# A change to a kernel

A Trainium2 kernel in raw Bass. Each change is traced through the code before it is run; then its result is given, and at the end why.

## The inputs

From the reference program:

~~~python
kernel_name = 'mk_macaron_d1_jaxref_r4_59a0f5'
~~~

The reference program's inputs, by name, type and shape:

~~~text
L0_attn_x: float32 [8, 1024, 256]
L0_attn_W: float32 [256, 256]
L0_attn_k_norm_w: float32 [16]
L0_attn_o_norm_w: float32 [256]
L0_attn_o_norm_b: float32 [256]
L0_attn_eta_raw: float32 [16]
L0_attn_lam_logit: float32 [16]
L0_ffn_wf: float32 [256, 256]
L0_ffn_uf: float32 [256, 256]
L0_ffn_bf: float32 [256]
L0_ffn_wi: float32 [256, 256]
L0_ffn_ui: float32 [256, 256]
L0_ffn_bi: float32 [256]
L0_ffn_wc: float32 [256, 256]
L0_ffn_uc: float32 [256, 256]
L0_ffn_bc: float32 [256]
L0_ffn_wo: float32 [256, 256]
L0_ffn_uo: float32 [256, 256]
L0_ffn_bo: float32 [256]
L0_ffn_in_c: float32 [256]
~~~

## The kernel

This version passes the check below. Parts that the changes do not touch are left out, as marked.

~~~python
from contextlib import ExitStack
import concourse.bass as bass
from concourse import mybir
F32 = mybir.dt.float32
I32 = mybir.dt.int32
ALU = mybir.AluOpType
ACT = mybir.ActivationFunctionType
AX = mybir.AxisListType
P = 128
B, L, D, H = 8, 1024, 256, 16
HD = D // H
KT = D // P
NB = L // P
C = 16
Q = 4
SETS = 4
LS = P // SETS
CHUNKS = L // 32
# ... lines 19 to 21 left out
WF, WI, WC, WO, WS, UF, UI, UC, UO = range(9)
class Link:
    def __init__(self, eng, sem, base):
        self.eng, self.sem, self.at = eng, sem, base
# ... lines 26 to 31 left out
    def wait_pos(self):
        wait_pos(self.eng, self.sem, self.at)
RSQRT_OPS = 11
LN_OPS = RSQRT_OPS + 1
# ... lines 36 to 51 left out
    def __init__(self, stats, unread, name, sem):
        self.neg_mean, self.var, self.total = stats[:, 0, :], stats[:, 1, :], stats[:, 2, :]
        self.x, self.a, self.rs, self.nm = (stats[:, k, :] for k in range(3, 7))
        self.unread = unread
        self.summed, self.spread, self.means = (sem(f"{name}_{k}") for k in ("summed", "spread", "means"))
        self.found, self.applied = sem(f"{name}_found"), sem(f"{name}_applied")
        self.bn_done = sem(f"{name}_bn_done")
# ... lines 59 to 75 left out
    def coefficients(self, dve, n, ops=range(LN_OPS)):
# ... lines 77 to 85 left out
    def stats_bn(self, dve, n, src, stats):
        link = Link(dve, self.bn_done, 16 * n)
        for b in range(8):
            link(dve.bn_stats(stats[:, b, 0:6], src[:, b, :]))
# ... lines 90 to 101 left out
    def apply(self, act, n, dst, src, tiles):
        act.wait_ge(self.found, (n + 1) * LN_OPS)
        for b in tiles:
            act.activation(dst[:, b, :], src[:, b, :], ACT.Identity, bias=self.nm[:, b:b + 1],
                           scale=self.rs[:, b:b + 1]).then_inc(self.applied, 1)
class Block:
    def __init__(self, n):
        self.n, self.p = n, n % 2
        self.real = 0 <= n < NB
        self.reuses = n >= 2
        self.landed = 16 * (n // 2 + 1)
    def ahead(self, d):
        return Block(self.n + d)
def wait_pos(eng, sem, value):
    if value > 0:
        eng.wait_ge(sem, value)
class Bank:
    def __init__(self, k, ps, sem):
        self.ps, self.full, self.read = ps, sem(f"bank{k}_full"), sem(f"bank{k}_read")
PERIOD = {0: [(2, "g23"), (1, "ln2")],
# ... lines 122 to 124 left out
          4: [(2, "tt"), (1, "v23"), (2, "ta0"), (1, "keys")],
          5: [(2, "ta1")],
# ... lines 127 to 151 stand in the diff
            put(banks[k % len(banks)], *key)
            turn[banks] = k + 1
    def pairs(banks, *keys):
        for key in keys:
            for par in range(2):
# ... lines 157 to 197 stand in the diff
        def sb(name, shape):
            return ctx.enter_context(nc.sbuf_tensor(name, shape, F32))[:]
        def sem(name):
            return ctx.enter_context(nc.semaphore(name))
# ... lines 202 to 207 stand in the diff
        wt = sb("wt", [P, 9, KT, D])
        colv = sb("colv", [P, 4, KT])
        rowv = sb("rowv", [P, 4, D])
# ... lines 211 to 228 left out
        rms = sb("rms", [P, P])
        BD = B * D
        io = sb("ffn_rows", [P, 4 * BD])
        def rows_of(k):
            return io[:, k * BD:(k + 1) * BD].rearrange("p (b d) -> p b d", b=B)
        def cols_of(v):
            return v.rearrange("p (k b c) -> p k b c", k=KT, b=B)
        xn, xt = rows_of(0), [rows_of(2), rows_of(3)]
        xn_flat = io[:, 0:BD]
# ... lines 238 to 240 left out
        ig = sb("ig", [P, D])
        cterm = sb("cterm", [P, D])
# ... lines 243 to 249 stand in the diff
        zbd = sb("zbd", [P, LS, SETS * HD])
        es = [sb(f"e{k}", [P, LS * HD]) for k in range(2)]
        key_rows = sb("key_rows", [P, BD])
        kv = [sb(f"kv{k}", [P, P * 2 * HD]) for k in range(2)]
        kg_rows = sb("kg_rows", [P, 2 * BD])
        key_cols = sb("key_cols", [P, BD])
        key_half = sb("key_half", [P, BD])
# ... lines 257 to 269 stand in the diff
            eng.wait_ge(bank[k].full, o + 1)
            return bank[k]
        def emptied(eng, *key):
            k, o = FILL[key]
            eng.wait_ge(bank[k].read, o + 1)
        def by_turns(name):
            return [sem(f"{name}{p}") for p in range(2)]
        x_in = by_turns("p1_x_in")
        GATES = [(w, u, j * D + m * P, m) for w, u, j in ((WF, UF, 0), (WI, UI, 1)) for m in range(KT)]
        CAND = [(WC, UC, m * P, m) for m in range(KT)]
        XMM = [(0, w, col, m, k) for w, _, col, m in GATES for k in range(KT)] + \
              [(1, w, col, m, k) for w, _, col, m in CAND for k in range(KT)]
        CMM = [(0, u, col, m, k) for _, u, col, m in GATES for k in range(KT)] + \
# ... lines 283 to 297 stand in the diff
                    pe.wait_ge(self.ln.applied, 8 * b.n + 4 * r + 4)
                    dst = refill(pe, self.fr, b.n, j)
                    for e in range(4):
                        mm = pe.transpose(dst.ps[:, e * P:(e + 1) * P], xn[:, 4 * r + e, k * P:(k + 1) * P], ident)
                    mm.then_inc(dst.full, 1)
            def act_front(self, act, b, fills):
                for j in fills:
                    r, k = j // 2, j % 2
                    if j == 0:
                        wait_pos(act, self.h_full, 4 * (b.n + 1 - len(self.xnT)))
                    src = filled(act, self.fr, b.n, j)
                    act.copy(self.xnT[b.n % len(self.xnT)][:, k, 4 * r:4 * r + 4, :],
                             src.ps.rearrange("p (r c) -> p r c", r=4)).then_inc(src.read, 1)
            def act_apply(self, act, b, tiles):
                if b.n > 0:
# ... lines 313 to 320 stand in the diff
                        break
                    g, w, col, m, k = (XMM + CMM)[x]
                    if x == 0:
                        if t == 0:
# ... lines 325 to 331 stand in the diff
                        wait_pos(pe, self.g_read, 8 * b.n + t - turns + 1)
                    if x == NX:
                        pe.wait_ge(self.c_done, 8 * b.n + t)
                    rhs = self.xnT[b.n % len(self.xnT)][:, k, t, :] if x < NX else cst[:, k * P:(k + 1) * P]
                    mm = pe.matmul(banks[g][:, col:col + P], wt[:, w, k, m * P:(m + 1) * P], rhs,
                                   start=(x in (0, FI)), stop=(k == KT - 1 and (t == 0 or x >= NX)),
                                   skip_group_check=True)
                    last = x + (NX if t == 0 else 0)
                    if last in (NX + FI - 1, 2 * NX - 1):
# ... lines 341 to 347 stand in the diff
                    wait_pos(act, self.c_done, 8 * b.n + t - 1)
                    for g in range(2):
# ... lines 350 to 360 left out
            def dve_step(self, dve, b, t, parts=(0, 1)):
# ... lines 362 to 372 left out
                if 1 in parts:
                    dve.wait_ge(self.g_read, 8 * b.n + t + 1)
                    dve.tensor_tensor(ig, gates[q][:, 1, :], gates[q][:, 2, :], ALU.mult).then_inc(self.products, 1)
                    dve.wait_ge(self.products, 2 * (8 * b.n + t + 1))
                    dve.tensor_tensor(cst, fc, ig, ALU.add).then_inc(self.c_done, 1)
            def pe_cterm(self, pe, b):
                pe.wait_ge(self.c_done, 8 * b.n + 8)
                dst = refill(pe, self.ct, b.n)
                for k in range(KT):
                    mm = pe.matmul(dst.ps[:, 0:D], cst[:, k * P:(k + 1) * P], wt[:, UO, k, :],
                                   start=(k == 0), stop=(k == KT - 1))
                mm.then_inc(dst.full, 1)
# ... lines 385 to 397 stand in the diff
                src = filled(dve, self.ct, b.n)
                wait_pos(dve, self.h_read, 5 * b.n)
                dve.tensor_tensor(cterm, src.ps[:, 0:D], rowv[:, 0, :], ALU.add).then_inc(src.read, 1)
            def dve_h(self, dve, b, j):
# ... lines 402 to 408 stand in the diff
                h = self.hs[j % len(self.hs)]
                act.activation(h, h, ACT.Tanh).then_inc(self.h_act, 1)
            def dve_x(self, dve, b, j):
                dve.wait_ge(self.h_act, 4 * b.n + j + 1)
# ... lines 413 to 419 stand in the diff
        sq_done, ms_done, key_done, halves, g_half, solved = (
            sem(f"p1_{k}") for k in ("sq_done", "ms_done", "key_done", "halves", "g_half", "solved"))
        KEY_OPS = 3
        MS_OPS = 1 + RSQRT_OPS + 2
        SOLVE = 2 + 2 * (C - 2)
# ... lines 425 to 431 left out
        inv4 = inv.rearrange("p (n j i) -> p n j i", j=C, i=C)
        def by_head(v):
# ... lines 434 to 441 stand in the diff
            return v[:, 8 * gh:8 * gh + 8, 2 * pp + par, :, :]
        def fills_of(name):
            return (0, 1) if name.endswith("01") else (2, 3)
        def prep_dve(dve, n, name):
            b = Block(n)
            link = Link(dve, ms_done, n * MS_OPS)
            if name == "ln2":
                dve.wait_ge(ff.x_done, 4 * (n + 1))
# ... lines 450 to 575 left out
        def xs_of(f, par):
            kh = f % 2
# ... lines 578 to 584 stand in the diff
                    dve.tensor_tensor(inv.rearrange("p (n j i) -> p i n j", j=C, i=C)[:, 4 * j:4 * j + 4, :, :],
                                      src.ps.rearrange("p (i n j) -> p i n j", i=4, j=C),
                                      mt.rearrange("p j i -> p i j")[:, 4 * j:4 * j + 4, :].unsqueeze(2).to_broadcast([P, 4, 8, C]),
                                      ALU.mult).then_inc(src.read, 1)
                link = Link(dve, solved, base)
                emptied(dve, "gt", n, 2)
                emptied(dve, "gt", n, 3)
# ... lines 592 to 601 stand in the diff
                v = prod[:, 0:8 * m * w].rearrange("p (n j i) -> p n j i", n=8, i=w)
# ... lines 603 to 607 left out
            if name == "tt":
                for j in (1, 3):
# ... lines 610 to 612 left out
                    ins.then_inc(src.read, 1)
# ... lines 614 to 618 left out
        def solve_act(act, n, name):
# ... lines 620 to 634 left out
        def solve_pe(pe, n, name, parts=(0, 1)):
# ... lines 636 to 679 left out
        LAST = Block(NB - 1)
        def blocks(count):
            return [Block(i) for i in range(count)]
        def pieces(eng, b, t, prep, solve):
            for behind, name in PERIOD[t]:
                if 0 <= b.n - behind < NB:
                    prep(eng, b.n - behind, name)
                    solve(eng, b.n - behind, name)
        def store_x1(sp, b):
            sp.wait_ge(ff.x_done, 4 * (b.n + 1))
            sp.dma_start(x1_d[b.n], xt[b.p]).then_inc(x_out[b.p], 16)
        def store_kg(sp, b):
            sp.wait_ge(key_done, KEY_OPS * b.n + 2)
            sp.dma_start(kg_d[b.n], kg_rows).then_inc(kg_out, 16)
        def store_alpha(sp, b):
            emptied(sp, "al", b.n)
            sp.dma_start(alpha_d[b.n], alpha[:, 2, :]).then_inc(alpha_out, 16)
        def store_xs(sp, b, qp):
            for f in (2 * qp, 2 * qp + 1):
                for par in range(2):
                    emptied(sp, "ta", b.n, f, par)
# ... lines 701 to 707 stand in the diff
                    if prep.ahead(2).real:
# ... lines 709 to 718 stand in the diff
                    store_kg(sp, prep)
                if solve.real:
# ... lines 721 to 727 stand in the diff
                        tables_dve(dve, t)
                    if t == 0 and b.ahead(-1).real:
# ... lines 730 to 741 left out
                ff.dve_x(dve, b, 1)
                ff.dve_h(dve, b, 3)
# ... lines 744 to 750 stand in the diff
                    if split:
                        solve_pe(pe, b.n - 2, f"ta{t - 4}", (0,))
# ... lines 753 to 773 left out
        def act_norm(act, b, tiles):
            if tiles[0] == 0:
# ... lines 776 to 782 stand in the diff
                        for j in (2, 3):
# ... lines 784 to 794 left out
                if b.ahead(1).real:
# ... lines 796 to 824 stand in the diff
            sp.wait_ge(xs_stored, 16 * (j // 2 + 1))
            sp.dma_start(xsb[:, 2 * C * LS * a:2 * C * LS * a + C * LS], xs_d[j][:, C * LS * a:C * LS * (a + 1)]).then_inc(xs_in[a], 16)
        def load_kg(sp, s):
            j, a = divmod(s, 2)
            n, q = j // Q, j % Q
            wait_pos(sp, kte_full, s - 1)
            sp.wait_ge(kg_out, 16 * (n + 1))
            tok = 32 * q + C * a
            for g in range(Q):
                sp.dma_start(kgb[32 * g + C * a:32 * g + C * a + C, a, :],
                             kg_d[n][tok:tok + C, 8 * P * g:8 * P * (g + 1)]).then_inc(kg_in[a], 16)
# ... lines 836 to 842 stand in the diff
            for kk in range(8):
                for g in range(Q):
                    k = 8 * g + kk
                    mm = pe.matmul(E_BANK[32 * g:32 * g + 32, 64 * kk:64 * kk + 64], xs_cols[:, k, C * a:C * a + 2 * C], zbd[:, k, :],
                                   start=True, stop=True, skip_group_check=True)
            mm.then_inc(ks_full, 1)
        def hop_update_pe(pe, s):
# ... lines 850 to 858 stand in the diff
                for g in range(Q):
                    k = 8 * g + kk
                    mm = pe.matmul(S_BANKS[:, k, :], kgb[32 * g:32 * g + 32, a, P * kk:P * kk + P], es[a][32 * g:32 * g + 32, 64 * kk:64 * kk + 64],
                                   start=True, stop=True, skip_group_check=True)
            mm.then_inc(kte_full, 1)
        def hop_act(act, s):
            j, a = divmod(s, 2)
            act.wait_ge(ks_full, s + 1)
            wait_pos(act, aligned[a], 16 * Q * j)
            act.copy(es[a], E_BANK).then_inc(e_done, 1)
# ... lines 869 to 875 stand in the diff
            act.wait_ge(kte_full, s + 1)
# ... lines 877 to 883 stand in the diff
                if c not in by_act(s):
                    dve.tensor_copy(state_of(zbd, c), state_of(S_BANKS, c)).then_inc(z_done, 1)
        def hop_sp(sp, s):
# ... lines 887 to 1096 stand in the diff
                                                  ("w_in", "v_in", "id_zero", "ident", "vec", "act", "uc"))
# ... lines 1098 to 1263 left out
~~~

## The check

Each version is built for the chip and then run in the instruction-level simulator with its race detector on. The run must end, and the outputs must be finite and agree with the reference within bounds. A version can fail by a data race, a semaphore race, a deadlock, NaN or inf, wrong values, a read of memory that it has not written, or a refusal by the build. The simulator fills memory that was never written with NaN and refuses most reads of bytes that still belong to an earlier tile.

## Change 1, to the kernel above

~~~diff
--- before.py
+++ after.py
@@ -127,25 +127,25 @@
           6: [(2, "ta2"), (1, "kt"), (1, "km0")],
           7: [(2, "ta3")],
           8: [(1, "g01"), (1, "km1")]}
-Y, Z = NB - 2, NB - 1
-TAIL = [[(Y, "g23"), (Z, "ln2")],
-        [(Y, "gt"), (Y, "inv1"), (Z, "apply")],
-        [(Y, "al"), (Z, "lt"), (Y, "inv2")],
-        [(Z, "v01"), (Y, "inv3"), (Z, "rms")],
-        [(Y, "tt"), (Z, "v23"), (Y, "ta0"), (Z, "keys")],
-        [(Y, "ta1"), (Y, "ta2")],
-        [(Z, "kt"), (Z, "km0"), (Y, "ta3")],
-        [(Z, "g01"), (Z, "km1"), (Z, "g23")],
-        [(Z, "gt"), (Z, "inv1"), (Z, "inv2")],
-        [(Z, "al"), (Z, "inv3")],
-        [(Z, "tt"), (Z, "ta0")],
-        [(Z, "ta1"), (Z, "ta2")],
-        [(Z, "ta3")]]
+HOPS = 2 * CHUNKS
+TILE = 8
+SOLO = 6
+JOIN = TILE * SOLO
+FIRST_HOP = JOIN + 1
+SECOND = TILE * NB
+AT_POST = TILE
+END = SECOND + TILE * NB + 3
+def hop_at(i):
+    s = i - FIRST_HOP
+    return s if 0 <= s < HOPS else None
 def fill_table():
-    table, counts, turn = {}, [0] * 8, {}
+    table, counts, turn, behind_hop, ahead_of_hop = {}, [0] * 8, {}, {}, {}
+    last_hop = None
     def put(bank, *key):
         table[key] = (bank, counts[bank])
         counts[bank] += 1
+        if bank >= 4:
+            behind_hop[key] = last_hop
     def singles(banks, *keys):
         for key in keys:
             k = turn.get(banks, 0)
@@ -157,41 +157,48 @@
                 put(banks[par], *key, par)
     def four(name, n, js=range(4)):
         return [(name, n, j) for j in js]
-    def piece(name, n, one, two):
+    def piece(name, n):
         if not 0 <= n < NB:
             return
         if name in ("gt", "tt", "lt", "kt"):
-            singles(one, *four(name, n))
+            singles((4, 5), *four(name, n))
         elif name == "al":
-            singles(one, ("al", n))
+            singles((4, 5), ("al", n))
         elif name in ("v01", "v23"):
-            singles(one, *four("v", n, (0, 1) if name == "v01" else (2, 3)))
+            singles((4, 5), *four("v", n, (0, 1) if name == "v01" else (2, 3)))
         elif name in ("g01", "g23"):
-            pairs(two, *four("g", n, (0, 1) if name == "g01" else (2, 3)))
+            pairs((6, 7), *four("g", n, (0, 1) if name == "g01" else (2, 3)))
         elif name in ("ta0", "ta1", "ta2", "ta3"):
-            pairs(two, ("ta", n, int(name[2])))
+            pairs((6, 7), ("ta", n, int(name[2])))
     singles((4, 5), *four("fr1", 0))
-    for b in range(NB):
+    for b in range(SOLO):
         for t in range(9):
             if (b, t) == (0, 4):
                 singles((4, 5), ("tab", 0))
             for behind, name in PERIOD[t]:
-                piece(name, b - behind, (4, 5), (6, 7))
+                piece(name, b - behind)
         singles((4, 5), ("ct1", b))
-        if b + 1 < NB:
-            singles((4, 5), *four("fr1", b + 1))
-    early = list(counts)
-    for s in range(len(TAIL)):
-        for n, name in TAIL[s]:
-            piece(name, n, (2,), (0, 1))
-    for n in range(NB + 1):
-        if n < NB:
-            singles((2,), *four("fr2", n, (0, 1)))
-        if n:
-            singles((2,), ("ct2", n - 1))
-        if n < NB:
+        singles((4, 5), *four("fr1", b + 1))
+    for i in range(JOIN, END):
+        b, t = divmod(i, TILE)
+        n = b - NB
+        if t == 0 and b == NB - 1:
+            singles((4, 5), *four("fr1", b))
+        if t == 0 and n == 0:
+            singles((4, 5), *four("fr2", n))
+        if t == 0 and 0 < n < NB:
             singles((2,), *four("fr2", n, (2, 3)))
-    return table, early, counts
+        if hop_at(i) is not None:
+            last_hop = hop_at(i)
+            ahead_of_hop[last_hop] = list(counts)
+        for behind, name in PERIOD[t] + (PERIOD[TILE] if t == TILE - 1 else []):
+            piece(name, b - behind)
+        if t == TILE - 1:
+            if 0 < n + 1 < NB:
+                singles((2,), *four("fr2", n + 1, (0, 1)))
+            if n < NB:
+                singles((2,), ("ct1", b) if n < 0 else ("ct2", n))
+    return table, behind_hop, ahead_of_hop
 def build(nc, x, weights, cols, rows, lanes, out):
     ctx = ExitStack()
     with ctx:
@@ -202,6 +209,7 @@
         x1_d = nc.dram_tensor("x1_scratch", (NB, P, B, D), F32).ap()
         xs_d = nc.dram_tensor("xs_scratch", (CHUNKS, P, LS * 32), F32).ap()
         kg_d = nc.dram_tensor("kg_scratch", (NB, P, 2 * P * HD), F32).ap()
+        e_d = nc.dram_tensor("e_scratch", (2, P, P * HD), F32).ap()
         alpha_d = nc.dram_tensor("alpha_scratch", (NB, P, P), F32).ap()
         x_v = x.rearrange("b (n p) d -> n p b d", p=P)
         out_v = out.rearrange("b (n p) d -> n p b d", p=P)
@@ -243,7 +251,7 @@
         hs_all = sb("hs", [P, 4 * D])
         r_lam, r_g, rms_x, rms_a = (hs_all[:, 2 * D + k * P:2 * D + (k + 1) * P] for k in range(4))
         hs = [hs_all[:, 2 * D * j:2 * D * (j + 1)].rearrange("p (e d) -> p e d", e=2) for j in range(2)]
-        stats_buf = [sb(f"ln_stats{k}", [P, 7, B]) for k in range(2)]
+        stats_buf = [sb(f"ln_stats{k}", [P, 7, B]) for k in range(4)]
         bn_buf = [sb(f"ln_bn{k}", [P, B, 8]) for k in range(3)]
         xsb = sb("xsb", [P, 3 * C * LS])
         kgb = sb("kgb", [P, 2, SETS * 8 * 2 * HD])
@@ -257,13 +265,17 @@
         inv_cols = sb("inv_cols", [P, 2 * BD])
         xs_out = sb("xs_out", [P, BD])
         inv = sb("inv", [P, P * C])
+        prod = sb("prod", [P, 8 * 56])
         psum = ctx.enter_context(nc.psum_tensor("ps", [P, 8 * 512], F32))[:]
         ps = [psum[:, 512 * k:512 * k + 512] for k in range(8)]
         bank = [Bank(k, ps[k], sem) for k in range(8)]
-        FILL, EARLY, _ = fill_table()
+        FILL, BEHIND_HOP, AHEAD_OF_HOP = fill_table()
+        z_done = sem("p2_z_done")
         def refill(pe, *key):
             k, o = FILL[key]
             wait_pos(pe, bank[k].read, o)
+            if BEHIND_HOP.get(key) is not None:
+                pe.wait_ge(z_done, SETS * (BEHIND_HOP[key] + 1))
             return bank[k]
         def filled(eng, *key):
             k, o = FILL[key]
@@ -283,15 +295,23 @@
               [(1, u, col, m, k) for _, u, col, m in CAND for k in range(KT)]
         NX, FI = len(XMM), len(GATES) * KT
         class Ffn:
-            def __init__(self, tag, fr, ct, hs, fi_b, g_b, h_b, freed, xnT):
+            def __init__(self, tag, fr, ct, hs, solo, stats, xnT):
                 self.fr, self.ct, self.hs = fr, ct, hs
-                self.fi_b, self.g_b, self.h_b, self.freed, self.xnT = fi_b, g_b, h_b, freed, xnT
-                self.ln = LayerNorm(stats_buf[0], xn[:, 0:4, :], f"{tag}_ln", sem)
+                self.solo, self.xnT = solo, xnT
+                self.ln = LayerNorm(stats, xn[:, 0:4, :], f"{tag}_ln", sem)
                 self.fi_full, self.fi_read = sem(f"{tag}_fi_full"), sem(f"{tag}_fi_read")
                 self.g_full, self.g_read = sem(f"{tag}_g_full"), sem(f"{tag}_g_read")
                 self.products, self.c_done = sem(f"{tag}_fc_ig"), sem(f"{tag}_c_done")
                 self.h_full = sem(f"{tag}_h_full")
                 self.h_read, self.h_act, self.x_done = sem(f"{tag}_h_read"), sem(f"{tag}_h_act"), sem(f"{tag}_x_done")
+            def fi_b(self, b):
+                return [ps[0], ps[1]] if b.n < self.solo else [ps[0]]
+            def g_b(self, b):
+                return [ps[2], ps[3]] if b.n < self.solo else [ps[1]]
+            def h_b(self, b):
+                return [ps[0], ps[2], ps[1], ps[3]] if b.n < self.solo else [ps[0], ps[1], ps[0], ps[1]]
+            def freed(self, b, t):
+                return (3, 5)[t] if b.n < self.solo else 5
             def pe_front(self, pe, b, fills):
                 for j in fills:
                     r, k = j // 2, j % 2
@@ -313,8 +333,9 @@
                     filled(act, self.fr, b.n - 1, 3)
                 self.ln.apply(act, b.n, xn, xt[b.p], tiles)
             def pe_step(self, pe, b, t, lo=0, hi=2 * NX):
-                turns = len(self.fi_b)
-                banks = (self.fi_b[t % turns], self.g_b[t % turns])
+                fi_b, g_b = self.fi_b(b), self.g_b(b)
+                turns = len(fi_b)
+                banks = (fi_b[t % turns], g_b[t % turns])
                 full = (self.fi_full, self.g_full)
                 for x in range(lo, hi):
                     if t == 0 and x >= NX:
@@ -325,7 +346,7 @@
                             emptied(pe, self.fr, b.n, 2)
                             emptied(pe, self.fr, b.n, 3)
                         if t < turns:
-                            wait_pos(pe, self.h_read, 5 * (b.n - 1) + self.freed[t])
+                            wait_pos(pe, self.h_read, 5 * (b.n - 1) + self.freed(b, t))
                         else:
                             pe.wait_ge(self.fi_read, 8 * b.n + t - turns + 1)
                     if x == FI and t > 0:
@@ -341,7 +362,8 @@
                         mm.then_inc(full[g], 1)
             def act_step(self, act, b, t, parts=(0, 1)):
                 q = t % 2
-                fi, gb = self.fi_b[t % len(self.fi_b)], self.g_b[t % len(self.g_b)]
+                fi_b, g_b = self.fi_b(b), self.g_b(b)
+                fi, gb = fi_b[t % len(fi_b)], g_b[t % len(g_b)]
                 bias = bias0 if t == 0 else colv
                 if 0 in parts:
                     act.wait_ge(self.fi_full, 8 * b.n + t + 1)
@@ -385,13 +407,14 @@
             def pe_h(self, pe, b, j):
                 if j == 0:
                     pe.wait_ge(self.fi_read, 8 * b.n + 8)
-                if self.h_b[j] is self.g_b[-1]:
+                h_b = self.h_b(b)
+                if h_b[j] is self.g_b(b)[-1]:
                     pe.wait_ge(self.g_read, 8 * b.n + 8)
-                if j >= 2 and self.h_b[j] is self.h_b[j - 2]:
+                if j >= 2 and h_b[j] is h_b[j - 2]:
                     pe.wait_ge(self.h_read, 5 * b.n + j)
                 for e in range(2):
                     for k in range(KT):
-                        mm = pe.matmul(self.h_b[j][:, e * D:(e + 1) * D], self.xnT[b.n % len(self.xnT)][:, k, 2 * j + e, :], wt[:, WO, k, :],
+                        mm = pe.matmul(h_b[j][:, e * D:(e + 1) * D], self.xnT[b.n % len(self.xnT)][:, k, 2 * j + e, :], wt[:, WO, k, :],
                                        start=(e == 0 and k == 0), stop=(k == KT - 1), skip_group_check=True)
                 mm.then_inc(self.h_full, 1)
             def dve_cterm(self, dve, b):
@@ -402,7 +425,7 @@
                 dve.wait_ge(self.h_full, 4 * b.n + j + 1)
                 emptied(dve, self.ct, b.n)
                 wait_pos(dve, self.x_done, 4 * b.n + j + 1 - len(self.hs))
-                dve.tensor_tensor(self.hs[j % len(self.hs)], self.h_b[j].rearrange("p (e d) -> p e d", e=2),
+                dve.tensor_tensor(self.hs[j % len(self.hs)], self.h_b(b)[j].rearrange("p (e d) -> p e d", e=2),
                                   cterm.unsqueeze(1).to_broadcast([P, 2, D]), ALU.add).then_inc(self.h_read, 2 if j == 0 else 1)
             def act_h(self, act, b, j):
                 act.wait_ge(self.h_read, 5 * b.n + j + 2)
@@ -413,7 +436,7 @@
                 v = xt[b.p][:, 2 * j:2 * j + 2, :]
                 dve.scalar_tensor_tensor(out=v, in0=self.hs[j % len(self.hs)], scalar=0.5, in1=v,
                                          op0=ALU.mult, op1=ALU.add).then_inc(self.x_done, 1)
-        ff = Ffn("f1", "fr1", "ct1", hs, ps[0:2], ps[2:4], [ps[0], ps[2], ps[1], ps[3]], (3, 5), [cols_of(io[:, BD:2 * BD])])
+        ff = Ffn("f1", "fr1", "ct1", hs, SOLO, stats_buf[0], [cols_of(io[:, BD:2 * BD])])
         x_out = by_turns("p1_x_out")
         kg_out, xs_stored, alpha_out = sem("p1_kg_out"), sem("p1_xs_stored"), sem("p1_alpha_out")
         ln2 = LayerNorm(stats_buf[1], None, "p1_ln2", sem)
@@ -434,8 +457,6 @@
             return v.rearrange("p (g d) -> p g d", d=HD)
         def kv_of(n):
             return kv[n % 2].rearrange("p (l w) -> p l w", w=2 * HD)
-        def prod_of(n):
-            return xn_flat[:, 4 * D:4 * D + 8 * 56] if n + 2 < NB else hs_all[:, 0:8 * 56]
         def gram_of(f, par):
             gh, pp = f // 2, f % 2
             v = gram.rearrange("p (g r e) i -> p g r e i", r=4, e=2)
@@ -578,7 +599,6 @@
             return xs_rows[:, par, 16 * kh:16 * kh + 16, :]
         def solve_dve(dve, n, name):
             base = n * SOLVE
-            prod = prod_of(n)
             if name == "gt":
                 for j in range(4):
                     src = filled(dve, "gt", n, j)
@@ -592,10 +612,6 @@
                 link(dve.tensor_scalar(alpha_l.rearrange("p (n i) -> p n i", i=C), diagonal(inv4), sc[:, 3:4], 1.0, ALU.mult, ALU.add))
                 link.wait()
                 link(dve.memset(diagonal(inv4), 1.0))
-                if n + 2 < NB:
-                    filled(dve, "fr1", n + 2, 3)
-                else:
-                    dve.wait_ge(ff.x_done, 4 * NB)
             for m in INV.get(name, ()):
                 link = Link(dve, solved, base + 2 + 2 * (C - 2 - m))
                 w = C - 1 - m
@@ -701,7 +717,7 @@
             at = Q * b.n + 2 * qp
             sp.dma_start(xs_d[at:at + 2].rearrange("r p f -> p r f"), xs_out.rearrange("p (r f) -> p r f", r=2)).then_inc(xs_stored, 16)
         def first_sp(sp):
-            for b in blocks(NB):
+            for b in blocks(SOLO):
                 prep, solve = b.ahead(-1), b.ahead(-2)
                 if prep.real:
                     store_x1(sp, prep)
@@ -709,10 +725,6 @@
                         sp.wait_ge(ln2.applied, 8 * (prep.n + 1))
                         sp.wait_ge(x_out[prep.p], prep.landed)
                         sp.dma_start(xt[prep.p], x_v[prep.n + 2]).then_inc(x_in[prep.p], 16)
-                    if b.n == NB - 1:
-                        for s in range(2):
-                            load_xs(sp, s)
-                            load_kg(sp, s)
                 if solve.real:
                     store_alpha(sp, solve)
                 if prep.real:
@@ -721,7 +733,7 @@
                     for qp in range(2):
                         store_xs(sp, solve, qp)
         def first_dve(dve):
-            for b in blocks(NB):
+            for b in blocks(SOLO):
                 for t in range(8):
                     ff.dve_step(dve, b, t)
                     if b.n == 0:
@@ -744,7 +756,7 @@
                 if b.n > 0:
                     prep_dve(dve, b.n - 1, "km1")
         def first_pe(pe):
-            for b in blocks(NB):
+            for b in blocks(SOLO):
                 for t in range(8):
                     split = t in (5, 6, 7) and b.n >= 2
                     ff.pe_step(pe, b, t, 0, NX)
@@ -776,7 +788,7 @@
                 act.wait_ge(x_in[b.p], b.landed)
             ff.ln.sums(act, b.n, xt[b.p], tiles)
         def first_act(act):
-            for b in blocks(NB):
+            for b in blocks(SOLO):
                 for t in range(8):
                     ff.act_step(act, b, t)
                     if t == 0 and b.ahead(-1).real:
@@ -796,29 +808,18 @@
                     ff.act_front(act, b.ahead(1), range(4))
         late = kv[0]
         fg = Ffn("f2", "fr2", "ct2", hs + [late[:, BD + k * 512:BD + (k + 1) * 512].rearrange("p (e d) -> p e d", e=2) for k in range(2)],
-                 [ps[0]], [ps[1]], [ps[0], ps[1], ps[0], ps[1]], (5,), [cols_of(io[:, BD:2 * BD]), cols_of(late[:, 0:BD])])
-        ln3 = LayerNorm(stats_buf[1], None, "p2_ln", sem)
+                 0, stats_buf[2], [cols_of(io[:, BD:2 * BD]), cols_of(late[:, 0:BD])])
+        ln3 = LayerNorm(stats_buf[3], None, "p2_ln", sem)
         E_BANK = ps[3]
         S_BANKS = psum[:, 4 * 512:8 * 512].rearrange("p (k w) -> p k w", w=SETS * HD)
-        HOPS = 2 * CHUNKS
-        TILE = 8
-        AT_POST = 8
-        AT_FFN = AT_POST + 6
         POST_OPS = 3 * B
-        END = TILE * NB + AT_FFN + 3
-        ks_full, e_done, kte_full, z_done = (sem(f"p2_{k}") for k in ("ks_full", "e_done", "kte_full", "z_done"))
+        ks_full, e_done, kte_full = (sem(f"p2_{k}") for k in ("ks_full", "e_done", "kte_full"))
         aligned = by_turns("p2_aligned")
-        y_done, post_done = sem("p2_y_done"), sem("p2_post_done")
+        y_in, y_done, post_done = sem("p2_y_in"), sem("p2_y_done"), sem("p2_post_done")
         xs_in, kg_in = by_turns("p2_xs_in"), by_turns("p2_kg_in")
         alpha_in = by_turns("p2_alpha_in")
         x1_in, o_out = by_turns("p2_x1_in"), by_turns("p2_out")
-        ytok = key_half
-        yb = ytok.rearrange("p (b d) -> p b d", b=B)
         xs_cols = xsb.rearrange("p (t k) -> p k t", k=LS)
-        def e_of_tile(n):
-            if n == 0:
-                return xn_flat
-            return kg_rows[:, 0:BD] if n % 2 == 1 else key_cols
         def load_xs(sp, s):
             j, a = divmod(s, 2)
             wait_pos(sp, ks_full, s - 1)
@@ -836,7 +837,7 @@
         def hop_states_pe(pe, s):
             j, a = divmod(s, 2)
             if s == 0:
-                pe.wait_ge(ff.h_read, 5 * NB)
+                pe.wait_ge(ff.h_read, 5 * SOLO)
             wait_pos(pe, z_done, SETS * s)
             wait_pos(pe, e_done, s)
             pe.wait_ge(xs_in[a], 16 * (j + 1))
@@ -850,9 +851,8 @@
             j, a = divmod(s, 2)
             if s == HOPS - 1:
                 return
-            if s == 0:
-                for k in range(4, 8):
-                    pe.wait_ge(bank[k].read, EARLY[k])
+            for k in range(4, 8):
+                wait_pos(pe, bank[k].read, AHEAD_OF_HOP[s][k])
             pe.wait_ge(e_done, s + 1)
             pe.wait_ge(kg_in[a], 64 * (j + 1))
             for kk in range(8):
@@ -869,7 +869,7 @@
         def state_of(v, c):
             return v[32 * c:32 * c + HD, :, HD * c:HD * c + HD]
         def by_act(s):
-            return range(0 if s < len(TAIL) else 2, SETS)
+            return range(0 if s + FIRST_HOP < SECOND + 2 * TILE else 2, SETS)
         def state_act(act, s):
             if s == HOPS - 1:
                 return
@@ -877,7 +877,7 @@
             for c in by_act(s):
                 act.copy(state_of(zbd, c), state_of(S_BANKS, c)).then_inc(z_done, 1)
         def state_dve(dve, s):
-            if s == HOPS - 1 or s < len(TAIL):
+            if s == HOPS - 1 or len(by_act(s)) == SETS:
                 return
             dve.wait_ge(kte_full, s + 1)
             for c in range(SETS):
@@ -887,210 +887,239 @@
             j, a = divmod(s, 2)
             n, q = j // Q, j % Q
             if q == 0 and a == 0:
-                if n == 0:
-                    filled(sp, "fr1", NB - 1, 3)
-                    sp.wait_ge(solved, SOLVE * (NB - 2))
-                elif n == 1:
-                    sp.wait_ge(kg_out, 16 * NB)
-                elif n == 2:
-                    filled(sp, "g", NB - 1, 3, 0)
-                    filled(sp, "g", NB - 1, 3, 1)
-                if n >= 2:
-                    sp.wait_ge(y_done, 2 * (n - 1))
+                wait_pos(sp, y_in, 16 * (n - 1))
             sp.wait_ge(e_done, s + 1)
             for g in range(Q):
                 tok = slice(32 * q + C * a, 32 * q + C * a + C)
-                sp.dma_start(e_of_tile(n)[tok, 4 * P * g:4 * P * (g + 1)],
+                sp.dma_start(e_d[n % 2, tok, 4 * P * g:4 * P * (g + 1)],
                              es[a][32 * g + C * a:32 * g + C * a + C, :]).then_inc(aligned[a], 16)
-        def post_of(s):
-            n, u = divmod(s - AT_POST, TILE)
-            return (Block(n), u) if s >= AT_POST and n < NB else (None, None)
-        def post_dve(dve, s):
-            b, u = post_of(s)
+        def post_of(i):
+            n, u = divmod(i - FIRST_HOP - AT_POST, TILE)
+            return (Block(n), u) if 0 <= n < NB else (None, None)
+        def post_dve(dve, i):
+            b, u = post_of(i)
             if b is None:
                 return
             n = b.n
-            if u == 0:
-                for a in range(2):
-                    dve.wait_ge(aligned[a], 16 * Q * Q * (n + 1))
+            if u == 1:
+                dve.wait_ge(y_in, 16 * (n + 1))
                 dve.wait_ge(alpha_in[b.p], b.landed)
-                if n == 0:
-                    filled(dve, "g", NB - 1, 3, 0)
-                    filled(dve, "g", NB - 1, 3, 1)
-                wait_pos(dve, post_done, POST_OPS * n)
                 for half in range(2):
                     lane = slice(64 * half, 64 * half + 64)
-                    dve.tensor_tensor(by_head(ytok)[:, lane, :], by_head(e_of_tile(n))[:, lane, :],
+                    dve.tensor_tensor(by_head(xn_flat)[:, lane, :], by_head(xn_flat)[:, lane, :],
                                       alpha[:, b.p, lane].unsqueeze(2).to_broadcast([P, 64, HD]), ALU.mult).then_inc(y_done, 1)
                 dve.wait_ge(y_done, 2 * (n + 1))
-                ln3.stats_bn(dve, n, yb, bn_buf[1])
-            elif u == 1:
+                ln3.stats_bn(dve, n, xn, bn_buf[1])
+            elif u == 2:
                 ln3.coefficients_bn(dve, n, bn_buf[1])
-            elif u == 4:
+            elif u == 5:
                 dve.wait_ge(post_done, POST_OPS * (n + 1))
                 fg.ln.stats_bn(dve, n, xt[b.p], bn_buf[2])
                 fg.ln.coefficients_bn(dve, n, bn_buf[2])
-        def post_act(act, s, half):
-            b, u = post_of(s)
+        def post_act(act, i, half):
+            b, u = post_of(i)
             if b is None:
                 return
-            if u == 2:
-                ln3.apply(act, b.n, yb, yb, range(4 * half, 4 * half + 4))
-            elif u == 5:
-                if b.n == 0 and half == 0:
-                    act.wait_ge(y_done, 2)
-                fg.act_apply(act, b, range(4 * half, 4 * half + 4))
-        def post_pool(pool, s):
-            b, u = post_of(s)
+            tiles = range(4 * half, 4 * half + 4)
+            if u == 3:
+                ln3.apply(act, b.n, xn, xn, tiles)
+            elif u == 6:
+                fg.ln.apply(act, b.n, xn, xt[b.p], tiles)
+        def post_pool(pool, i):
+            b, u = post_of(i)
             if b is None:
                 return
             n, p = b.n, b.p
             if u == 2:
                 pool.wait_ge(x1_in[p], b.landed)
                 for r in range(8):
+                    pool.tensor_tensor(xt[p][:, r, :], xt[p][:, r, :], rowv[:, 2, :], ALU.add).then_inc(post_done, 1)
+            if u == 3:
+                for r in range(8):
                     pool.wait_ge(ln3.applied, 8 * n + r + 1)
-                    pool.tensor_tensor(yb[:, r, :], yb[:, r, :], rowv[:, 1, :], ALU.mult).then_inc(post_done, 1)
-                    pool.tensor_tensor(xt[p][:, r, :], xt[p][:, r, :], rowv[:, 2, :], ALU.add).then_inc(post_done, 1)
-                    pool.wait_ge(post_done, POST_OPS * n + 3 * r + 2)
-                    pool.tensor_tensor(xt[p][:, r, :], xt[p][:, r, :], yb[:, r, :], ALU.add).then_inc(post_done, 1)
-        def step_of(s):
-            n, t = divmod(s - AT_FFN, TILE)
-            return (Block(n), t) if s >= AT_FFN and n < NB else (None, None)
-        def ending(s):
-            n, t = divmod(s - AT_FFN, TILE)
-            return Block(n - 1) if t == 0 and 1 <= n <= NB else None
-        def starting(s):
-            b, u = post_of(s)
-            return b if u == 5 else None
+                    pool.tensor_tensor(xn[:, r, :], xn[:, r, :], rowv[:, 1, :], ALU.mult).then_inc(post_done, 1)
+                    pool.wait_ge(post_done, POST_OPS * n + 8 + 2 * r + 1)
+                    pool.tensor_tensor(xt[p][:, r, :], xt[p][:, r, :], xn[:, r, :], ALU.add).then_inc(post_done, 1)
+        def step_of(i):
+            b, t = divmod(i, TILE)
+            if b < NB:
+                return ff, Block(b), t
+            return (fg, Block(b - NB), t) if b < 2 * NB else (None, None, t)
+        def ending(i):
+            b, t = divmod(i, TILE)
+            if t != 0 or i == JOIN or b > 2 * NB:
+                return None, None
+            return (ff, Block(b - 1)) if b <= NB else (fg, Block(b - 1 - NB))
+        def starting(i):
+            n, t = divmod(i + 1 - SECOND, TILE)
+            return Block(n) if t == 0 and 0 < n < NB else None
+        def period_of(i):
+            b, t = divmod(i, TILE)
+            return Block(b), t
         def second_pe(pe):
-            for s in range(END):
-                b, t = step_of(s)
-                done, nxt = ending(s), starting(s)
-                if s < HOPS:
+            for i in range(JOIN, END):
+                f, b, t = step_of(i)
+                s = hop_at(i)
+                old, done = ending(i)
+                nxt = starting(i)
+                if s is not None:
                     hop_states_pe(pe, s)
-                if t == 0 or done is not None:
+                for r in range(2):
+                    if t == 0 and f is fg and b.n > 0:
+                        fg.pe_front(pe, b, (2 + r,))
+                    if done is not None:
+                        old.pe_h(pe, done, 2 + r)
+                if i == SECOND or (t == 0 and f is ff and i > JOIN):
+                    f.pe_front(pe, b, range(4))
+                if i == SECOND:
+                    pe.wait_ge(ff.h_read, 5 * NB)
+                if f is not None:
+                    f.pe_step(pe, b, t, *((0, NX) if t == 0 else (NX, NX + FI)))
+                if s is not None:
+                    hop_update_pe(pe, s)
+                if f is not None and t > 0:
+                    f.pe_step(pe, b, t, NX + FI, 2 * NX)
+                if f is not None and t < 7:
+                    f.pe_step(pe, b, t + 1, 0, NX)
+                pieces(pe, *period_of(i), prep_pe, solve_pe)
+                if t == 7 and f is not None:
+                    prep = b.ahead(-1) if f is ff else Block(NB - 1) if b.n == 0 else None
                     for r in range(2):
-                        if t == 0:
-                            fg.pe_front(pe, b, (2 + r,))
-                        if done is not None:
-                            fg.pe_h(pe, done, 2 + r)
-                if t == 0:
-                    if b.n == 0:
-                        for par in range(2):
-                            emptied(pe, "ta", NB - 1, 3, par)
-                    fg.pe_step(pe, b, 0, 0, NX)
-                elif b is not None:
-                    fg.pe_step(pe, b, t, NX, NX + FI)
-                if s < HOPS:
-                    hop_update_pe(pe, s)
-                if b is not None and t > 0:
-                    fg.pe_step(pe, b, t, NX + FI, 2 * NX)
-                if b is not None and t < 7:
-                    fg.pe_step(pe, b, t + 1, 0, NX)
-                tail_pieces(s, prep_pe, solve_pe, pe)
-                for r in range(2):
-                    if t == 7:
-                        fg.pe_h(pe, b, r)
-                    if nxt is not None:
-                        fg.pe_front(pe, nxt, (r,))
-                if t == 7:
-                    fg.pe_cterm(pe, b)
-        def tail_pieces(s, prep, solve, eng):
-            for n, name in TAIL[s] if s < len(TAIL) else ():
-                prep(eng, n, name)
-                solve(eng, n, name)
+                        f.pe_h(pe, b, r)
+                        if prep is not None:
+                            gram_pe(pe, prep.n, r)
+                        if nxt is not None:
+                            fg.pe_front(pe, nxt, (r,))
+                    f.pe_cterm(pe, b)
         def second_act(act):
-            for s in range(END):
-                if s == 0:
+            for i in range(JOIN, END):
+                f, b, t = step_of(i)
+                s = hop_at(i)
+                old, done = ending(i)
+                nxt = starting(i)
+                if s is not None:
+                    hop_act(act, s)
+                post_act(act, i, 0)
+                if t == 0 and f is fg and b.n > 0:
+                    fg.act_front(act, b, (2, 3))
+                elif i == SECOND or (t == 0 and f is ff and i > JOIN):
+                    f.act_front(act, b, range(4))
+                if f is not None:
+                    f.act_step(act, b, t, (0,))
+                if s is not None:
+                    state_act(act, s)
+                if f is not None:
+                    f.act_step(act, b, t, (1,))
+                if i == JOIN:
                     for j in (2, 3):
-                        ff.act_h(act, LAST, j)
-                b, t = step_of(s)
-                done, nxt = ending(s), starting(s)
-                if s < HOPS:
-                    hop_act(act, s)
-                post_act(act, s, 0)
-                if t == 0:
-                    fg.act_front(act, b, (2, 3))
-                if b is not None:
-                    fg.act_step(act, b, t, (0,))
-                if s < HOPS:
-                    state_act(act, s)
-                if b is not None:
-                    fg.act_step(act, b, t, (1,))
+                        ff.act_h(act, Block(SOLO - 1), j)
                 if done is not None:
-                    for j in range(4):
-                        fg.act_h(act, done, j)
-                tail_pieces(s, prep_act, solve_act, act)
-                post_act(act, s, 1)
+                    for j in (2, 3) if old is ff else range(4):
+                        old.act_h(act, done, j)
+                pieces(act, *period_of(i), prep_act, solve_act)
+                if i // TILE == SOLO:
+                    if t in (3, 4):
+                        act_norm(act, b.ahead(1), range(4 * (t - 3), 4 * (t - 3) + 4))
+                    if t in (6, 7):
+                        ff.act_apply(act, b.ahead(1), range(4 * (t - 6), 4 * (t - 6) + 4))
+                post_act(act, i, 1)
+                if t == 7 and f is not None:
+                    if f is ff or b.n == 0:
+                        prep_act(act, i // TILE - 1, "g01")
+                    if f is ff:
+                        for j in (0, 1):
+                            ff.act_h(act, b, j)
                 if nxt is not None:
                     fg.act_front(act, nxt, (0, 1))
         def second_dve(dve):
-            for s in range(END):
-                b, t = step_of(s)
-                done = ending(s)
-                if s == 0:
-                    for j in (2, 3):
-                        ff.dve_x(dve, LAST, j)
+            for i in range(JOIN, END):
+                f, b, t = step_of(i)
+                s = hop_at(i)
+                old, done = ending(i)
                 if done is not None:
                     for j in (2, 3):
-                        fg.dve_h(dve, done, j)
-                if b is not None:
-                    fg.dve_step(dve, b, t, (0,))
-                if s < HOPS:
+                        if old is ff:
+                            ff.dve_x(dve, done, j - 2)
+                        old.dve_h(dve, done, j)
+                if f is not None:
+                    f.dve_step(dve, b, t, (0,))
+                if s is not None:
                     state_dve(dve, s)
-                if b is not None:
-                    fg.dve_step(dve, b, t, (1,))
-                if t == 7:
-                    fg.dve_cterm(dve, b)
+                if f is not None:
+                    f.dve_step(dve, b, t, (1,))
+                if i == JOIN:
+                    for j in (2, 3):
+                        ff.dve_x(dve, Block(SOLO - 1), j)
+                if done is not None:
+                    for j in (2, 3) if old is ff else range(4):
+                        old.dve_x(dve, done, j)
+                if i // TILE == SOLO and t == 5:
+                    ff.ln.coefficients(dve, b.n + 1)
+                pieces(dve, *period_of(i), prep_dve, solve_dve)
+                post_dve(dve, i)
+                if t == 7 and f is not None:
+                    prep = i // TILE - 1 if f is ff or b.n == 0 else None
+                    if prep is not None:
+                        prep_dve(dve, prep, "g01")
+                    f.dve_cterm(dve, b)
                     for j in (0, 1):
-                        fg.dve_h(dve, b, j)
-                if done is not None:
-                    for j in range(4):
-                        fg.dve_x(dve, done, j)
-                tail_pieces(s, prep_dve, solve_dve, dve)
-                post_dve(dve, s)
+                        f.dve_h(dve, b, j)
+                    if prep is not None:
+                        prep_dve(dve, prep, "km1")
         def second_pool(pool):
-            for s in range(END):
-                post_pool(pool, s)
+            for i in range(JOIN, END):
+                post_pool(pool, i)
         def second_sp(sp):
-            for s in range(END):
-                j, a = divmod(s, 2)
-                if s == 0:
-                    sp.wait_ge(x_out[0], 16 * (NB // 2))
-                    sp.wait_ge(ln2.applied, 8 * (NB - 1))
-                    sp.dma_start(xt[0], x1_d[0]).then_inc(x1_in[0], 16)
-                if s == 1:
-                    store_x1(sp, LAST)
-                if s == 3:
-                    sp.wait_ge(ln2.applied, 8 * NB)
-                    sp.wait_ge(x_out[1], 16 * (NB // 2))
-                    sp.dma_start(xt[1], x1_d[1]).then_inc(x1_in[1], 16)
-                if s == 5:
-                    store_kg(sp, LAST)
-                if s in (6, 7):
-                    store_xs(sp, LAST.ahead(-1), s - 6)
-                if s in (12, 13):
-                    store_xs(sp, LAST, s - 12)
-                if s in (2, 9):
-                    store_alpha(sp, LAST.ahead(-1) if s == 2 else LAST)
-                if s % TILE == 4 and s < HOPS:
-                    n = s // TILE
+            for s in range(2):
+                load_xs(sp, s)
+                load_kg(sp, s)
+            for i in range(JOIN, END):
+                b, t = divmod(i, TILE)
+                s = hop_at(i)
+                cur, u = post_of(i)
+                if u == 0:
+                    n = cur.n
+                    for a in range(2):
+                        sp.wait_ge(aligned[a], 16 * Q * Q * (n + 1))
+                    if n == 0:
+                        filled(sp, "fr1", NB - 1, 3)
+                    else:
+                        filled(sp, "fr2", n - 1, 3)
+                    sp.dma_start(xn_flat, e_d[n % 2]).then_inc(y_in, 16)
                     wait_pos(sp, y_done, 2 * (n - 1))
                     sp.wait_ge(alpha_out, 16 * (n + 1))
                     sp.dma_start(alpha[:, n % 2, :], alpha_d[n]).then_inc(alpha_in[n % 2], 16)
-                if s < HOPS:
+                if s is not None:
                     hop_sp(sp, s)
-                if s + 2 < HOPS:
-                    load_xs(sp, s + 2)
-                    load_kg(sp, s + 2)
-                left = ending(s - 1) if s > 0 else None
-                if left is not None:
-                    sp.wait_ge(fg.x_done, 4 * (left.n + 1))
-                    sp.dma_start(out_v[left.n], xt[left.p]).then_inc(o_out[left.p], 16)
-                left = ending(s - 2) if s > 1 else None
-                if left is not None and left.ahead(2).real:
-                    sp.wait_ge(o_out[left.p], left.landed)
-                    sp.dma_start(xt[left.p], x1_d[left.n + 2]).then_inc(x1_in[left.p], 16)
+                    if s + 2 < HOPS:
+                        load_xs(sp, s + 2)
+                        load_kg(sp, s + 2)
+                prep, solve = Block(b - 1), Block(b - 2)
+                if t == 0:
+                    if Block(b - 3).real and b > SOLO:
+                        store_xs(sp, Block(b - 3), 1)
+                    if prep.real:
+                        store_x1(sp, prep)
+                if t == 1 and prep.real:
+                    sp.wait_ge(ln2.applied, 8 * (prep.n + 1))
+                    sp.wait_ge(x_out[prep.p], prep.landed)
+                    if prep.ahead(2).real:
+                        sp.dma_start(xt[prep.p], x_v[prep.n + 2]).then_inc(x_in[prep.p], 16)
+                    else:
+                        sp.dma_start(xt[prep.p], x1_d[prep.n + 2 - NB]).then_inc(x1_in[prep.p], 16)
+                if t == 2 and solve.real:
+                    store_alpha(sp, solve)
+                if t == 5 and prep.real:
+                    store_kg(sp, prep)
+                if t == 6 and solve.real:
+                    store_xs(sp, solve, 0)
+                n = b - 1 - NB
+                if t == 1 and n >= 0:
+                    sp.wait_ge(fg.x_done, 4 * (n + 1))
+                    sp.dma_start(out_v[n], xt[n % 2]).then_inc(o_out[n % 2], 16)
+                if t == 2 and n >= 0 and n + 2 < NB:
+                    sp.wait_ge(o_out[n % 2], Block(n).landed)
+                    sp.dma_start(xt[n % 2], x1_d[n + 2]).then_inc(x1_in[n % 2], 16)
             for p in range(2):
                 sp.wait_ge(o_out[p], 16 * (NB // 2))
         w_in, v_in, id_z, id_d, cs, ca, cu = (sem(f"set_{s}") for s in
~~~

### Trace

1. Hunks in order.
- `TAIL` is removed. `SOLO=6`, `JOIN=48`, `FIRST_HOP=49`, `SECOND=64`, `END=131` and `hop_at` arrive.
- `fill_table` is rebuilt: pieces stay on banks 4-7, and `behind_hop` and `ahead_of_hop` are recorded.
- DRAM `e_d`, four `stats_buf`, and SBUF `prod` are added.
- `refill` gains a `z_done` wait, and `z_done` is created earlier.
- `Ffn` banks become functions of the block.
- `prod_of` and two DVE waits go.
- The first phase stops after six blocks.
- The E tile goes through `e_d` to `xn_flat` under `y_in`.
- Post, PE, ACT, DVE and SP loops are rewritten over i=48..130.

2. Space. `prod` is 448*4=1792 bytes per partition and two more stats buffers add 448, so growth is 2240. Several allocations are left out, so no total can be formed. One semaphore is added, `y_in`. Nothing printed refuses these.

3. Block 5 to block 6. Blocks 0-5 use fi banks 0,1 and g banks 2,3; block 6 uses only 0 and 1. `pe_step` for block 6, t=0 waits `h_read` 5*5+5=30, every h read of block 5. Bank 3 becomes `E_BANK` at hop 0 (i=49), behind `pe.wait_ge(ff.h_read, 5 * SOLO)`=30. Bank 2 is first refilled at i=55 by `("ct1",6)` with o=0 and so no read wait, but that same PE wait of 30 lies ahead in program order. Banks 0-3 close.

4. h banks of block 6 are 0,1,0,1. At i=56 PE runs `pe_h(6,2)`, waiting `h_read` 32. DVE issued `dve_h(6,0)` and `(6,1)` at i=55, giving 32 and 33. DVE at i=56 runs `dve_x(6,0)` before `dve_h(6,2)`, whose `x_done` wait is 24+3-2=25. `dve_x(6,0)` needs `h_act` 25 from ACT's i=55 `act_h`. Block 7, t=0 waits `h_read` 35, met by `dve_h(6,3)` at the top of i=56. No cycle.

5. Table order against PE order. i=56: fr1(7) in the table precedes hop 7; PE issues `pe_front` before `hop_update_pe`. i=64: fr2(0), four fills on banks 4,5, before hop 15; the same on PE. i=71: g01 on 6,7, then fr2(1) j=0,1 and ct2(0) on bank 2; PE gives gram, fronts 0 and 1, then cterm. i=72: fr2(1) j=2,3. The ranges end at n=7: `starting(119)` is block 7, and at i=127 `n+1<NB` fails. Counts agree.

6. Can S banks and pieces collide? For i=49, pieces have `behind_hop`=0, so PE waits `z_done` 4. `hop_update_pe(0)` is already issued and `state_act(0)` needs only `kte_full` 1. ACT ahead of it needs `fi_full` of (6,1), issued by PE before the update. Conversely update s waits the reads of `AHEAD_OF_HOP[s]`, all from i-1 or earlier or from the fronts of this i. ACT copies those fronts before `act_step`, hence before `state_act`. Middle trip s=31 (i=80): `by_act` becomes range(2,4), DVE takes sets 0 and 1, and the sum stays 4. Last, s=63 returns from update and states; no piece follows. Closed both ways.

7. E tile. Tile 0 is hops 0-7 at i=49..56. Each a has 4 hops*4 DMAs*16=256, and SP at i=57 waits `16 * Q * Q * (n + 1)`=256 on both, before `hop_sp(8)` can add. Full counts are awaited, as the Trainium skill's DMA page asks. Reuse of `e_d[n % 2]` by tile n waits `y_in` 16*(n-1), which covers the read of tile n-2. `y_in` never has two loads open: load n follows `filled(sp,"fr2",n-1,3)`, which rests on the LayerNorm of n-1 and so on `y_in` 16*n.

8. Who else holds `xn_flat` at i=57? PE's last ff transposes are fr1(7,3), waited. ff norm of block 7 used `xn` at i=51..55. `prod`, formerly inside `xn`, now has its own bytes, which is why `filled(dve,"fr1",n+2,3)` and the `x_done` wait could go; their only printed purpose was that alias. For n>=1 fr2(n-1,3) is at i=56+8n, one ahead of the load at 57+8n. Closed.

9. Post order for n=0: load i=57, DVE multiply and stats i=58, coefficients 59, ACT apply 60, pool 60, DVE norm 62, ACT apply 63, PE front 64. Pool's `POST_OPS * n + 8 + 2 * r + 1` counts eight adds first, then the multiply of row r: r=0 gives 9, r=7 gives 23, total 24=`POST_OPS`. Pool operands are all in SBUF. `fg.ln.apply` overwrites `xn` after `found`, which DVE raises after `post_done` 24. Removing `act_apply`'s fr wait is covered by step 8.

10. `xt`. At i=57 prep is block 6: SP waits `ln2.applied` 56 and `x_out[0]` 64, then loads `x1_d[0]`; pool reads at i=59. At i=65 block 1 loads; pool reads at 67. Later, block n+2 loads at i=74+8n after `o_out`, and pool needs it at 75+8n. Block 7 of ff loads at i=49, and `act_norm` is at 51. All close on landed counts.

11. SP is one in-order stream; can its waits starve a hop? Hop s+2 loads are issued at i(s), two ahead. `store_kg` at i=53 comes after the loads for hop 6. `store_xs(4,0)` at i=54 is what DVE's ta2 may need; SP ahead of it needs `kte_full` 6, from an update that waits only for reads up to i=53. Halves: (4,0) at 54, (4,1) at 56, (5,0) at 62, ..., (7,1) at 80, each once; blocks 0-3 were stored in the first phase. alpha(7) at 74 and kg(7) at 69 precede their readers.

12. Handover ff to fg. Does fg block 0 overwrite `xnT` under ff? PE issues `pe_h(7,2)`, `(7,3)` and then the fronts; ACT copies only after `fr2(0,j)` is full. The skill's tensor page says matmuls complete in program order, so the reads are finished. Gates: `gates[0]` last read at ff t=6 is covered by PE's `c_done` 63 before `fi_full` of t=7; `gates[1]` by `c_done` 64 in `pe_cterm`. `cst` is covered by DVE's `filled` ct1(7). Banks 0,1: `pe.wait_ge(ff.h_read, 5 * NB)`.

13. `late = kv[0]` is the sharper alias: block 6 is still in solve at i=64..71, and fg block 1 writes `kv[0]` on ACT at i=71, fg block 0 `hs[2]` on DVE at i=72. PE reads from block 6 precede fr2(1,0) in PE order. DVE work up to i=70 precedes `found` for block 1, which ACT awaited. The readers of `kv_of` are left out; whether a DVE read of it falls at i=71 is not printed, and of block 6 only ta3 runs there. `hs[1]` also holds the rms vectors, used at t=3 (i=67), between `ff.dve_x(7,3)` at 64 and `fg.dve_h(0,1)` at 71. No fault is shown.

14. Ends. i=128: `ending` gives fg block 7, `f` is None, and h 2,3 and x finish. i=129 stores the output; `o_out` 64 on each parity. All engines run the same range.

15. No printed line yields a fault. The riskiest new access is the `y_in` load into `xn_flat` at i=57, closed by `filled(sp, "fr1", NB - 1, 3)` with the `aligned` waits. The remaining risk is the unseen `kv[0]` reader and unseen space. The forecast is a pass.

Verdict before the run: it passes the check (chance of passing: 75 in 100).

### Result

The version passed the check. It also gave the right result on a Trainium2 chip.

## Why change 1 passed

A near version failed with a data race:

~~~text
PsumBankConflict: PSUM bank conflict (core 0): PE WRITE(ps) and the earlier DVE READ(ps) both use PSUM bank 0, partitions 0-31, and nothing orders them: the earlier instruction is DVE instruction #1151 and engine PE is only synchronized with DVE instructions through #1147.
Prior Instruction I-3701 : DVE TensorTensor wait:S[f1_x_done]>=29 out=[dt.float32@hs_set:[[1024, 128], [1, 512]]] in=[dt.float32@ps_set:[[4096, 128], [1, 512]], dt.float32@cterm_set:[[256, 128], [0, 2], [1, 256]]] op=AluOpType.add  update:S[f1_h_read]++1
[cut]
~~~

From that version to this one:

~~~diff
--- before.py
+++ after.py
@@ -972,4 +972,6 @@
                 if i == SECOND or (t == 0 and f is ff and i > JOIN):
                     f.pe_front(pe, b, range(4))
+                if i == SECOND:
+                    pe.wait_ge(ff.h_read, 5 * NB)
                 if f is not None:
                     f.pe_step(pe, b, t, *((0, NX) if t == 0 else (NX, NX + FI)))
~~~

The easiest place to break is the handover at i=64, where `fg` takes over banks 0 and 1 from `ff`. For `fg` block 0 the guard `wait_pos(pe, self.h_read, 5 * (b.n - 1) + self.freed(b, t))` uses `fg`'s own semaphore and evaluates to -5+5=0, so it emits no wait. The kernel before the change had `pe.wait_ge(ff.h_read, 5 * NB)` at hop 0, ahead of all `fg` work. The change lowers that to `5 * SOLO`=30, since `ff` still runs blocks 6 and 7.

What holds now is `if i == SECOND:` with `pe.wait_ge(ff.h_read, 5 * NB)`. Each block adds 2+1+1+1=5, so 40 means that DVE has read h 2 in bank 0 and h 3 in bank 1 of block 7. PE has already issued both h products, so the wait can be met.

The near version lacks exactly those two lines. Its DVE read waits `f1_x_done` >= 29 = 4*7+2+1-2, which is `dve_h` for block 7, j=2, on `ps[0]`. The PE instruction is not named; it is likely the first `fg` matmul of block 0. The rule comes from the message and from the Trainium skill's PSUM page: two engines must not access one bank and quadrant at once.

The trace in hindsight. Step 12 decided it, with "Banks 0,1: `pe.wait_ge(ff.h_read, 5 * NB)`". It is brief: it does not show that `fg`'s own wait is 0 at block 0, nor that the change lowered the hop 0 wait from 40 to 30. Step 15 ranks the `xn_flat` load as riskiest, while the near run broke at the bank handover. One step is inexact: step 8 places all of `prod` inside `xn`, but `prod_of` put it in `hs_all` for blocks 6 and 7, and the removed `x_done` wait guarded that alias; the new `prod` ends both, so its conclusion stands. Step 13 rested on left-out lines for the readers of `kv_of` and for the rms piece at t=3, and step 2 could form no space total. The result settles space and, for the inputs run, the values. The simulator reported no race on `kv[0]`, and the chip's outputs were right.

To carry over. When a second user of the same PSUM banks starts with its own semaphores, check that its first write waits on the previous user's last read, above all when the change lowers an older wait that used to cover it.
